# Transformer stages with top-2 expert mixtures, sparse top-k attention and cross attention

A Trainium2 kernel in raw Bass, and a series of changes to it. Each change is traced through the code, then its result is given.

The kernel runs six stages, `m0a`, `a0`, `m0b`, `m1a`, `a1` and `m1b`, over a residual `x` that stays in SBUF; SP loads it in and stores it at the end. Each compute engine queues the stages in that order through `run_all`, and a stage works in chunks of 512 columns or batches of 256, partly inside a `Fori` loop. PE writes matmuls and transposes into eight PSUM banks, ACT and DVE read the banks back and do elementwise work, and Pool computes the normalisation scales. One semaphore per kind of event counts finished tasks, and `wait(e, ev, n)` holds an engine until `n` of them are done. While a stage runs its last chunk, `ahead` queues the first tasks of the next stage beside it, so `bank[0]` and buffers such as `vb` and `s2b` pass from stage to stage under explicit counts.

## The inputs

The reference program's inputs, by name, type and shape:

~~~text
L0_attn_x: float32 [8, 256, 128]
L0_attn_Wq: float32 [128, 128]
L0_attn_bq: float32 [128]
L0_attn_Wk: float32 [128, 128]
L0_attn_bk: float32 [128]
L0_attn_Wv: float32 [128, 128]
L0_attn_bv: float32 [128]
L0_attn_Wo: float32 [128, 128]
L0_attn_bo: float32 [128]
L0_attn_Wd: float32 [64, 64]
L0_attn_bd: float32 [64]
L0_attn_Wg: float32 [64, 128]
L0_attn_bg: float32 [64]
L0_attn_Wgp: float32 [128, 64]
L0_attn_bgp: float32 [128]
L0_ffn_gate_w: float32 [128, 8]
L0_ffn_dense_1_w: float32 [8, 512, 128]
L0_ffn_dense_1_b: float32 [8, 512]
L0_ffn_dense_2_w: float32 [8, 128, 256]
L0_ffn_dense_2_b: float32 [8, 128]
L1_attn_source_embedding: float32 [256, 128]
L1_attn_value_embedding: float32 [256, 128]
L1_attn_Wq: float32 [128, 1024]
L1_attn_bq: float32 [1024]
L1_attn_Wk: float32 [128, 1024]
L1_attn_bk: float32 [1024]
L1_attn_Wv: float32 [128, 1024]
L1_attn_bv: float32 [1024]
L1_attn_Wo: float32 [1024, 128]
L1_attn_bo: float32 [128]
L1_attn_ln_g: float32 [128]
L1_attn_ln_b: float32 [128]
L1_ffn_W1: float32 [8, 256, 128]
L1_ffn_b1: float32 [8, 256]
L1_ffn_W2: float32 [8, 128, 256]
L1_ffn_b2: float32 [8, 128]
L1_ffn_Wg: float32 [8, 128]
L1_ffn_bg: float32 [8]
~~~

## The kernel

This version passes the check below. Parts that the changes do not touch are left out, as marked.

~~~python
from contextlib import ExitStack
import numpy as np
import concourse.bass as bass
from concourse import mybir
P = 128
F32 = mybir.dt.float32
BF16 = mybir.dt.bfloat16
U32 = mybir.dt.uint32
ALU = mybir.AluOpType
ACT = mybir.ActivationFunctionType
B, S, D = 8, 256, 128
T = B * S
NT = T // P
CT = 4
CN = CT * P
NC = NT // CT
E = 8
NSTAGES = 6
PARTS = 3
AHEAD = 3
ALPHA, LIMIT = 1.702, 9.0
LN_EPS, LN_EPS2 = 1e-5, 1e-12
H0, DH0 = 8, 16
TOPK = max(int(S * 0.1), 1)
ROUNDS = -(-TOPK // 8)
H1, DH1 = 16, 64
FB = H1 // 2
# ... lines 28 to 42 left out
PKB, NB = fields(("identb", P), ("sel", E * P), ("blkT", FB // 2 * P))
class Chain:
    def __init__(self, eng, sem, base, met):
        self.eng, self.sem, self.base, self.n, self.met = eng, sem, base, 0, met
    def __call__(self, ins):
        self.n += 1
        ins.then_inc(self.sem, 1)
        alone(self.eng, self.sem, self.base + self.n, self.met)
def wait(eng, ev, n):
    if not isinstance(n, int) or n > 0:
        eng.wait_ge(ev, n + 1)
# ... lines 54 to 60 left out
def build(nc, packed, packed_b, x_in, out):
    ctx = ExitStack()
    with ctx:
        def sb(name, cols, dt=F32, rows=P):
            return ctx.enter_context(nc.sbuf_tensor(name, [rows, cols], dt))
        def sem(name):
            return ctx.enter_context(nc.semaphore(name))
        counted = []
        def events(stage, names):
            made = {n: sem(f"{stage}_{n}") for n in names}
            counted.extend(made.values())
            return made
        bank = [ctx.enter_context(nc.psum_tensor(f"bank{i}", [P, CN], F32)) for i in range(8)]
# ... lines 74 to 78 left out
        where.update({k: (pkb, a, b) for k, (a, b) in PKB.items()})
        def cst(name, a=0, b=None, rows=slice(0, P)):
            t, lo, hi = where[name]
            return t[rows, lo + a:hi if b is None else lo + b]
# ... lines 83 to 108 left out
        class Moe:
# ... lines 110 to 117 left out
            PREP_LINKS = 12
            def dve_norm(self, e, c):
                g = self.base + c
                if isinstance(c, int) and c == 0:
# ... lines 122 to 129 left out
                i.then_inc(self.ev["mv"], 1)
            def pool_rstd(self, e, c):
                g = self.base + c
                alone(e, self.ev["mv"], g + 1, s_const)
                e.tensor_scalar(rstd[:, CT:2 * CT], mv[:, 1:2 * CT:2], LN_EPS, None, ALU.add).then_inc(self.ev["ve"], 1)
                wait(e, self.ev["ve"], g + 1)
                e.tensor_tensor(rstd[:, 0:CT], rstd[:, CT:2 * CT], mhalf[:, 0:CT], ALU.pow).then_inc(self.ev["rstd"], 1)
            def dve_xn(self, e, c):
                g = self.base + c
                wait(e, self.ev["rstd"], g + 1)
# ... lines 140 to 143 left out
                i.then_inc(self.ev["xn"], 1)
            def pe_T(self, e, c):
                g = self.base + c
                wait(e, self.ev["xn"], g + 1)
# ... lines 148 to 152 left out
            def act_xnT(self, e, c):
                g = self.base + c
                wait(e, self.ev["T"], g + 1)
                e.activation(xnT[:, bass.ds(c * CN, CN)], bank[0][:, :], ACT.Copy).then_inc(self.ev["xnT"], 1)
            def pe_LT(self, e, c):
                g = self.base + c
                wait(e, self.ev["xnT"], g + 1)
                e.matmul(bank[0][0:E, :], cst(self.k + "_gw"), xnT[:, bass.ds(c * CN, CN)],
                         start=True, stop=True).then_inc(self.ev["LT"], 1)
            def act_lgT(self, e, c):
                g = self.base + c
                wait(e, self.ev["LT"], g + 1)
                bias = cst(self.k + "_gb", rows=slice(0, E))
                e.activation(lgT[:, :], bank[0][0:E, :], ACT.Identity, bias=bias).then_inc(self.ev["lgT"], 1)
            def pe_LG(self, e, c):
# ... lines 168 to 172 left out
                i.then_inc(self.ev["LG"], 1)
            def dve_top2(self, e, c):
                g = self.base + c
                m = small
# ... lines 177 to 187 left out
            def act_th(self, e, c):
                g = self.base + c
                wait(e, self.ev["dif"], g + 1)
                e.activation(small["th"][:, :], small["dif"][:, :], ACT.Tanh, scale=0.5).then_inc(self.ev["th"], 1)
            def dve_comb(self, e, c):
                g = self.base + c
                m, ch = small, self.ch
                ids = midx[:, :].rearrange("p (t k) -> p t k", k=8)
                for k in range(2):
                    i = e.tensor_copy(m["idf"][:, k * CT:k * CT + CT], ids[:, :, k])
                ch(i)
                wait(e, self.ev["th"], g + 1)
                e.tensor_scalar(m["pw"][:, 0:CT], m["th"][:, :], 0.5, 0.5, ALU.mult, ALU.add)
                e.tensor_scalar(m["pw"][:, CT:2 * CT], m["th"][:, :], -0.5, 0.5, ALU.mult, ALU.add)
                def bc(a):
                    return a.unsqueeze(2).to_broadcast([P, 2 * CT, E])
                def wide(a):
                    return a.rearrange("p (k e) -> p k e", e=E)
                ch(e.tensor_tensor(wide(m["eq"][:, :]), wide(cst("iota")), bc(m["idf"][:, :]), ALU.is_equal))
                ch(e.tensor_tensor(wide(m["eq"][:, :]), wide(m["eq"][:, :]), bc(m["pw"][:, :]), ALU.mult))
                ch(e.tensor_tensor(m["comb"][:, :], m["eq"][:, 0:CT * E], m["eq"][:, CT * E:], ALU.add))
                part = comb3[:, :].rearrange("p (t k e) -> p t k e", k=PARTS, e=E)
                f = m["comb"][:, :].rearrange("p (t e) -> p t e", e=E)
                r = m["rest"][:, :].rearrange("p (t e) -> p t e", e=E)
                wait(e, self.ev["CT"], g)
                ch(e.tensor_copy(part[:, :, 0, :], f))
                ch(e.tensor_tensor(r, f, part[:, :, 0, :], ALU.subtract))
                ch(e.tensor_copy(part[:, :, 1, :], r))
                ch(e.tensor_tensor(r, r, part[:, :, 1, :], ALU.subtract))
                ch(e.tensor_copy(part[:, :, 2, :], r))
                e.sem_inc(self.ev["c3"], 1)
                assert ch.n == self.PREP_LINKS, ch.n
            def pe_CT(self, e, c):
                g = self.base + c
                wait(e, self.ev["c3"], g + 1)
                to = bank[0][:, :].bitcast(BF16)
                for t in range(CT):
                    i = e.transpose(to[0:PARTS * E, t * P:t * P + P], comb3[:, t * PARTS * E:(t + 1) * PARTS * E],
                                    cst("identb"))
                i.then_inc(self.ev["CT"], 1)
            def act_cT(self, e, c):
                g = self.base + c
                wait(e, self.ev["CT"], g + 1)
                e.activation(combT[:, bass.ds(c * CN, CN)], bank[0][:, :].bitcast(BF16)[0:PARTS * E, 0:CN],
                             ACT.Copy).then_inc(self.ev["cT"], 1)
            HOOKS = dict(
                dve={0: dve_norm, 1: dve_xn, 6: dve_top2, 8: dve_comb},
                pool={0: pool_rstd},
                pe={2: pe_T, 4: pe_LT, 5: pe_LG, 11: pe_CT},
                act={2: act_xnT, 4: act_lgT, 7: act_th, 11: act_cT})
            def hooks(self, which, e, u, c, nxt):
                if self.beside:
                    self.beside(which, e, u)
                if nxt is not None and u in self.HOOKS[which]:
                    self.HOOKS[which][u](self, e, nxt)
            def first(self, which, e, pos):
                if pos in self.HOOKS[which]:
                    self.HOOKS[which][pos](self, e, 0)
            def before(self, c, u, k):
                return (self.base + c) * 2 * E + (u - k if u < AHEAD else max(u - k, 0))
            def pe_first(self, e, c, u):
                g = self.base + c
                if u == 0:
                    wait(e, self.ev["xnT"], g + 1)
                wait(e, self.ev["s2"] if self.glu else self.ev["sg"], self.before(c, u, 1))
                xc = xnT[:, bass.ds(c * CN, CN)]
                if self.glu:
# ... lines 255 to 279 left out
            def act_unit(self, e, c, u):
                wait(e, self.ev["h"], (self.base + c) * 2 * E + u + 1)
                wait(e, self.ev["s2"], self.before(c, u, 1))
                o = sg[:, (u % 2) * CN:(u % 2 + 1) * CN]
                if self.glu:
# ... lines 285 to 288 left out
            def dve_h(self, e, c, u, ahead=True):
                wait(e, self.ev["s2"], (self.base + c) * 2 * E + u + 1)
                wait(e, self.ev["y"], self.before(c, u, 3) if ahead else (self.base + c) * 2 * E)
                e.scalar_tensor_tensor(out=hb[:, (u % 4) * CN:(u % 4 + 1) * CN], in0=vb[:, (u % 2) * CN:(u % 2 + 1) * CN],
                                       scalar=1.0 - LIMIT, in1=s2b[:, (u % 2) * CN:(u % 2 + 1) * CN],
                                       op0=ALU.max, op1=ALU.mult).then_inc(self.hbuf, 1)
            def dve_unit(self, e, c, u, last):
# ... lines 296 to 304 left out
                if self.glu:
                    e.scalar_tensor_tensor(out=s2b[:, q], in0=sg[:, q], scalar=SILU_MAX, in1=cb,
                                           op0=ALU.min, op1=ALU.mult).then_inc(self.ev["s2"], 1)
                    if last is not None:
                        self.dve_h(e, *last)
                else:
                    wait(e, self.ev["y"], self.before(c, u, 3))
                    e.tensor_tensor(hb[:, (u % 4) * CN:(u % 4 + 1) * CN], sg[:, q], cb, ALU.mult).then_inc(self.ev["s2"], 1)
            def rotated(self, c, nxt):
                own = [(c, u) for u in range(AHEAD, 2 * E)]
                return own + ([(nxt, u) for u in range(AHEAD)] if nxt is not None else [None] * AHEAD)
# ... lines 316 to 325 left out
            def pe_both(self, e, c, u):
                self.pe_first(e, c, u)
                if u % 2 == 0:
                    self.pe_comb(e, c, u // 2)
# ... lines 330 to 374 left out
            def pool_chunk(self, e, c, nxt):
                for u in range(2 * E):
                    self.hooks("pool", e, u, c, nxt)
                    if self.beside:
                        self.beside("pool", e, u + 0.5)
            def run(self, which, e, start, ahead, bank0_free):
                self.beside, self.bank0_free = None, bank0_free
                start(which, e)
                self.start(which, e)
                chunk = dict(pe=self.pe_chunk, act=self.act_chunk, dve=self.dve_chunk, pool=self.pool_chunk)[which]
                if self is m1a:
                    self.beside = a1.keys
                    chunk(e, 0, 1)
                    self.beside = None
                with e.Fori(1 if self is m1a else 0, NC - 1) as c:
                    chunk(e, c, c + 1)
                self.beside = ahead
                chunk(e, NC - 1, None)
        class Sparse:
            PAIRS = H0 // 2
            STEPS = 2 * PAIRS
            TK = 2 * (2 * ROUNDS - 1)
            SCALE = DH0 ** -0.5
            def __init__(self, name, x_ready):
                self.x_ready = x_ready
                self.ev = events(name, ("st", "mv", "ve", "rstd", "xn", "T", "xT", "q", "qe", "k", "ke", "V", "Ve", "th", "gs", "gp",
                          "gate", "S", "c", "tk", "nm", "e", "mk", "p", "PT", "pT", "PV", "den", "nrm", "aT", "aTe",
                          "ds", "mi", "mx", "o", "x"))
            def dve_norm(self, e, b, p):
                self.x_ready(e, b, p)
                for t in range(2):
# ... lines 406 to 410 left out
                i.then_inc(self.ev["mv"], 1)
            def pool_rstd(self, e, b, p):
                alone(e, self.ev["mv"], b + 1, s_const)
                e.tensor_scalar(rstd[:, CT:CT + 2], mv[:, 1:4:2], LN_EPS, None, ALU.add).then_inc(self.ev["ve"], 1)
                wait(e, self.ev["ve"], b + 1)
                e.tensor_tensor(rstd[:, 0:2], rstd[:, CT:CT + 2], mhalf[:, 0:2], ALU.pow).then_inc(self.ev["rstd"], 1)
            def dve_xn(self, e, b, p):
                wait(e, self.ev["rstd"], b + 1)
                wait(e, self.ev["T"], b)
# ... lines 420 to 422 left out
                i.then_inc(self.ev["xn"], 1)
            def pe_T(self, e, b, p):
                wait(e, self.ev["xn"], b + 1)
                wait(e, self.ev["gate"], b)
                for t in range(2):
                    i = e.transpose(bank[0][:, t * P:t * P + P], xn[:, t * P:t * P + P], cst("ident"))
                i.then_inc(self.ev["T"], 1)
            def act_xT(self, e, b, p):
                wait(e, self.ev["T"], b + 1)
                e.activation(axT[:, :], bank[0][:, 0:S], ACT.Copy, accum_out=xsum[:, :]).then_inc(self.ev["xT"], 1)
            def pe_q(self, e, b, p):
                wait(e, self.ev["xT"], b + 1)
                for n in range(2):
                    i = e.matmul(bank[0][:, n * S:n * S + S], cst("a0_wq", n * P, n * P + P), axT[:, :], start=True, stop=True)
                i.then_inc(self.ev["q"], 1)
# ... lines 438 to 459 left out
            def act_th(self, e, b, p):
                wait(e, self.ev["V"], b + 1)
                e.activation(gsm[:, 0:1], bank[0][0:64, S:S + 1], ACT.Tanh, bias=bgh[:, :], scale=0.5 / S).then_inc(self.ev["th"], 1)
            def dve_Ve(self, e, b, p):
                wait(e, self.ev["th"], b + 1)
                wait(e, self.ev["PV"], b * self.STEPS - self.STEPS if not isinstance(b, int) else max(b - 1, 0) * self.STEPS)
                for t in range(2):
                    e.tensor_tensor(V0[p][:, :].rearrange("p (t h d) -> p t h d", t=2, h=H0)[:, t, :, 0:DH0],
# ... lines 468 to 470 left out
            def pe_gp(self, e, b, p):
                alone(e, self.ev["Ve"], b + 1, s_const)
                e.matmul(bank[0][:, 0:1], cst("a0_wgp", rows=slice(0, 64)), gsm[:, 1:2], start=True, stop=True).then_inc(self.ev["gp"], 1)
            def dve_gate(self, e, b, p):
                wait(e, self.ev["gp"], b + 1)
# ... lines 476 to 537 left out
            def act_e(self, e, A, a):
                wait(e, self.ev["nm"], A + 1)
                if not (isinstance(A, int) and A < 2):
                    wait(e, self.ev["p"], A - 1)
                for n in range(2):
                    i = e.activation(eS[:, ((a % 2) * 2 + n) * S:((a % 2) * 2 + n + 1) * S],
                                     sS[:, (a % 4) * 2 * S + n * S:(a % 4) * 2 * S + n * S + S], ACT.Exp,
                                     bias=negm[:, (a % 2) * 2 + n:(a % 2) * 2 + n + 1], scale=self.SCALE)
                i.then_inc(self.ev["e"], 1)
# ... lines 547 to 559 left out
            def pe_PV(self, e, A, a):
                p, g, m = a // self.STEPS % 2, a // self.PAIRS % 2, a % self.PAIRS
                W = DH0 + 1
# ... lines 563 to 574 left out
            def dve_nrm(self, e, b, g):
                W = DH0 + 1
# ... lines 577 to 590 left out
            def act_aT(self, e, b, p):
                wait(e, self.ev["aT"], b + 1)
                e.activation(aT[:, :], bank[1][:, 0:S], ACT.Copy).then_inc(self.ev["aTe"], 1)
            def pe_ds(self, e, b, p):
                wait(e, self.ev["aTe"], b + 1)
                e.matmul(bank[1][:, 0:S], cst("a0_wd"), aT[:, :], start=True, stop=True).then_inc(self.ev["ds"], 1)
# ... lines 597 to 610 left out
            def dve_x(self, e, b, p):
                wait(e, self.ev["o"], b + 1)
                xb = x[:, bass.ds(b * S, S)]
                e.tensor_tensor(xb, bank[1][:, 0:S], xb, ALU.add).then_inc(self.ev["x"], 1)
            def batch(self, A, a):
                return A // self.STEPS if isinstance(A, int) else self.b_of(A, a)
            TASKS = dict(
# ... lines 618 to 627 left out
            def step(self, which, e, b, a, first=False, final=False):
                r = a % self.STEPS
                A = b * self.STEPS + r
                self.b_of = lambda A_, a_: b + (a_ // self.STEPS - a // self.STEPS)
                def at(n):
                    if first and r + n < 0 or final and r + n >= self.STEPS:
                        return None
                    return A + n, a + n
                def call(f, n):
                    if at(n) is not None:
                        f(e, *at(n))
# ... lines 639 to 673 left out
            def run(self, which, e, start, ahead, bank0_free):
                start(which, e)
                self.ahead = ahead
                for A in range(2):
                    if which == "pe":
                        self.pe_S(e, A, A)
                    if which == "act":
                        self.act_c(e, A, A)
                N_ = self.STEPS
                for r in range(N_):
                    self.step(which, e, 0, r, first=True)
                with e.Fori(0, (B - 2) // 2) as i:
                    for a in range(N_, 3 * N_):
                        self.step(which, e, 2 * i + a // N_, a)
                for r in range(N_):
                    self.step(which, e, B - 1, N_ + r, final=True)
                if which == "pe":
                    A = B * N_
                    self.pe_PT(e, A - 1, 2 * N_ - 1)
                    for n in (2, 1):
                        self.pe_PV(e, A - n, 2 * N_ - n)
                    self.pe_aT(e, B - 1, 1), self.pe_ds(e, B - 1, 1), self.pe_o(e, B - 1, 1)
                elif which == "act":
                    self.act_pT(e, B * N_ - 1, 2 * N_ - 1)
                    self.act_aT(e, B - 1, 1)
                elif which == "dve":
                    self.dve_nrm(e, B - 1, 1), self.dve_mix(e, B - 1, 1), self.dve_x(e, B - 1, 1)
# ... lines 701 to 708 left out
        def each_block(task, first, apart=1):
            return [(first + apart * f, task, f) for f in range(FB // 2)]
        class Cross:
            G = FB // 2
            base = 0
            def __init__(self, name, x_ready):
                self.x_ready = x_ready
                self.ev = events(name, ("st", "mv", "ve", "rstd", "xn", "T", "xT", "q", "rr", "mn", "ex", "eq", "sq", "ss", "sse", "ri", "sp", "rT",
                          "rp", "rb", "qn", "S", "e", "PV", "de", "den", "nrm", "O", "z", "z2", "st2", "mv2", "ve2",
                          "rstd2", "x", "V", "Ve", "keep"))
            def dve_norm(self, e, c):
                self.x_ready(e, c)
                for t in range(CT):
# ... lines 722 to 726 left out
                i.then_inc(self.ev["mv"], 1)
            def pool_rstd(self, e, c):
                alone(e, self.ev["mv"], c + 1, s_const)
                e.tensor_scalar(rstd[:, CT:2 * CT], mv[:, 1:2 * CT:2], LN_EPS, None, ALU.add).then_inc(self.ev["ve"], 1)
                wait(e, self.ev["ve"], c + 1)
                e.tensor_tensor(rstd[:, 0:CT], rstd[:, CT:2 * CT], mhalf[:, 0:CT], ALU.pow).then_inc(self.ev["rstd"], 1)
            def dve_xn(self, e, c):
                wait(e, self.ev["rstd"], c + 1)
                wait(e, self.ev["T"], c)
# ... lines 736 to 739 left out
                i.then_inc(self.ev["xn"], 1)
            def pe_T(self, e, c):
                wait(e, self.ev["xn"], c + 1)
                wait(e, self.ev["xT"], c)
                for t in range(CT):
                    i = e.transpose(bank[0][:, t * P:t * P + P], xn[:, t * P:t * P + P], cst("ident"))
                i.then_inc(self.ev["T"], 1)
            def act_xT(self, e, c):
                wait(e, self.ev["T"], c + 1)
                e.activation(xnT[:, bass.ds(c * CN, CN)], bank[0][:, :], ACT.Copy).then_inc(self.ev["xT"], 1)
            def to(self, u, f):
                f += self.G * u.g
                return u.to[:, f * u.N:f * u.N + u.N]
            def pe_q(self, e, u, f):
                if u.w == "q" and u.g == 0 and f == 0:
                    wait(e, self.ev["xT"], u.c + 1)
                wait(e, self.ev["mn"], self.G * u.n + f)
                if f == 0:
                    wait(e, self.ev["qn"], self.G * u.n)
                f += self.G * u.g
                e.matmul(bank[6][:, 0:u.N], cst("a1_w" + u.w, f * P, f * P + P), u.src, start=True, stop=True).then_inc(self.ev["q"], 1)
            def act_relu(self, e, u, f):
                F = f + self.G * u.g
                wait(e, self.ev["q"], self.G * u.n + f + 1)
                wait(e, self.ev["eq"], self.G * u.n + max(f - 1, 0))
                e.activation(rrb[:, (f % 2) * CN:(f % 2) * CN + u.N], bank[6][:, 0:u.N], ACT.Relu,
                             bias=cst("a1_b" + u.w, F, F + 1)).then_inc(self.ev["rr"], 1)
            def dve_min(self, e, u, f):
                F = f + self.G * u.g
                wait(e, self.ev["rr"], self.G * u.n + f + 1)
                wait(e, self.ev["eq"], self.G * u.n + max(f - 1, 0))
                e.tensor_scalar(exb[:, (f % 2) * CN:(f % 2) * CN + u.N], bank[6][:, 0:u.N], cst("a1_b" + u.w, F, F + 1),
                                0.0, ALU.add, ALU.min).then_inc(self.ev["mn"], 1)
            def act_ex(self, e, u, f):
                wait(e, self.ev["mn"], self.G * u.n + f + 1)
                b = slice((f % 2) * CN, (f % 2) * CN + u.N)
                e.activation(exb[:, b], exb[:, b], ACT.Exp).then_inc(self.ev["ex"], 1)
            def dve_elu(self, e, u, f):
                b = slice((f % 2) * CN, (f % 2) * CN + u.N)
                if u.w == "q" and f == 0:
                    v = 2 * H1 * u.c - H1 + H1 * u.g
                    wait(e, self.ev["S"], max(v, 0) if isinstance(v, int) else v)
                wait(e, self.ev["ex"], self.G * u.n + f + 1)
                e.scalar_tensor_tensor(out=self.to(u, f), in0=exb[:, b], scalar=-1.0, in1=rrb[:, b],
                                       op0=ALU.add, op1=ALU.add).then_inc(self.ev["eq"], 1)
            def act_sq(self, e, u, f):
                wait(e, self.ev["eq"], self.G * u.n + f + 1)
                wait(e, self.ev["ss"], self.G * u.n + max(f - 1, 0))
                e.activation(sqb[:, (f % 2) * CN:(f % 2) * CN + u.N], self.to(u, f), ACT.Square).then_inc(self.ev["sq"], 1)
# ... lines 789 to 794 left out
            def act_sse(self, e, u):
                wait(e, self.ev["ss"], self.G * u.n + self.G)
                wait(e, self.ev["ri"], u.n)
                e.activation(ssb[:, 0:u.N // P * FB], bank[7][:, 0:u.N // P * FB], ACT.Copy).then_inc(self.ev["sse"], 1)
# ... lines 799 to 803 left out
            def dve_split(self, e, u):
                ch = Chain(e, self.ev["sp"], u.n * 5, s_const)
                n = u.N // P
                part = rp3[:, 0:n * PARTS * FB].rearrange("p (t k h) -> p t k h", k=PARTS, h=FB)
                r = rib[:, 0:n * FB].rearrange("p (t h) -> p t h", h=FB)
                wait(e, self.ev["ri"], u.n + 1)
                wait(e, self.ev["rT"], u.n)
                for k in range(PARTS):
                    ch(e.tensor_copy(part[:, :, k, :], r))
                    if k < PARTS - 1:
                        ch(e.tensor_tensor(r, r, part[:, :, k, :], ALU.subtract))
            def pe_rT(self, e, u):
                wait(e, self.ev["sp"], u.n * 5 + 5)
                to = bank[7][:, :].bitcast(BF16)
                for t in range(u.N // P):
                    i = e.transpose(to[0:PARTS * FB, t * P:t * P + P], rp3[:, t * PARTS * FB:(t + 1) * PARTS * FB], cst("identb"))
                i.then_inc(self.ev["rT"], 1)
            def act_rT(self, e, u):
                wait(e, self.ev["rT"], u.n + 1)
                wait(e, self.ev["rb"], self.G * u.n)
                e.activation(rp[:, 0:u.N], bank[7][:, :].bitcast(BF16)[0:PARTS * FB, 0:u.N], ACT.Copy).then_inc(self.ev["rp"], 1)
            def pe_rb(self, e, u, f):
                wait(e, self.ev["rp"], u.n + 1)
                wait(e, self.ev["qn"], self.G * u.n + max(f - 1, 0))
                e.matmul(bank[6 + f % 2][:, 0:u.N], cst("blkT", f * P, f * P + P, slice(0, PARTS * FB)), rp[:, 0:u.N],
                         start=True, stop=True).then_inc(self.ev["rb"], 1)
            def dve_qn(self, e, u, f):
                wait(e, self.ev["rb"], self.G * u.n + f + 1)
                e.tensor_tensor(self.to(u, f), bank[6 + f % 2][:, 0:u.N], self.to(u, f), ALU.mult).then_inc(self.ev["qn"], 1)
            def pe_V(self, e, n):
                t, half = n // 2, n % 2
                wait(e, self.ev["Ve"], max(n - 1, 0))
                e.matmul(bank[6 + half][:, :], cst("a1_val", t * P, t * P + P), cst("a1_wv", half * CN, half * CN + CN),
                         start=True, stop=True).then_inc(self.ev["V"], 1)
            def dve_V(self, e, n):
                t, half = n // 2, n % 2
                wait(e, self.ev["V"], n + 1)
# ... lines 841 to 844 left out
            def pe_S(self, e, c, h):
                r, f = slice(64 * (h % 2), 64 * (h % 2) + 64), h // 2
                if h % 2 == 0:
                    wait(e, self.ev["qn"], FB * (c + 1) + f + 1)
                for t in range(2):
                    wait(e, self.ev["e"], 2 * (c * H1 + h) + t - 1 if h else 2 * c * H1)
                    e.matmul(bank[2 + t][:, :], kn[r, f * S + t * P:f * S + t * P + P], qn[r, f * CN:f * CN + CN],
                             start=True, stop=True).then_inc(self.ev["S"], 1)
            def act_e(self, e, c, h):
                for t in range(2):
                    wait(e, self.ev["S"], 2 * (c * H1 + h) + t + 1)
                    wait(e, self.ev["PV"], c * H1 + h - 1)
                    e.activation(AT[:, ((h % 2) * 2 + t) * CN:((h % 2) * 2 + t + 1) * CN], bank[2 + t][:, :], ACT.Exp,
                                 scale=DH1 ** -0.5).then_inc(self.ev["e"], 1)
# ... lines 859 to 868 left out
            def act_cp(self, e, c, h):
                f = h // 2
                own, other = (slice(0, 64), slice(64, P)) if h % 2 == 0 else (slice(64, P), slice(0, 64))
                q = slice((f % 2) * CN, (f % 2 + 1) * CN)
                wait(e, self.ev["PV"], c * H1 + h + 1)
                wait(e, self.ev["O"], FB * c + f - 1)
                e.activation(denb[own, q], bank[4 + h % 2][other, :], ACT.Copy)
                e.activation(ctxb[own, q], bank[4 + h % 2][own, :], ACT.Copy).then_inc(self.ev["de"], 1)
            def dve_rec(self, e, c, f):
                q = slice((f % 2) * CN, (f % 2 + 1) * CN)
                wait(e, self.ev["de"], c * H1 + 2 * f + 2)
                e.reciprocal(denb[:, q], denb[:, q]).then_inc(self.ev["den"], 1)
            def dve_nrm(self, e, c, f):
                q = slice((f % 2) * CN, (f % 2 + 1) * CN)
                wait(e, self.ev["den"], FB * c + f + 1)
                e.tensor_tensor(ctxb[:, q], ctxb[:, q], denb[:, q], ALU.mult).then_inc(self.ev["nrm"], 1)
            def pe_O(self, e, c, f):
                if f == 0:
                    wait(e, self.ev["z"], c)
                    e.matmul(bank[1][:, :], cst("ones", rows=slice(0, 1)), cst("a1_bo", rows=slice(0, 1)), start=True, stop=False)
                wait(e, self.ev["nrm"], FB * c + f + 1)
                for q in range(CT):
                    i = e.matmul(bank[1][:, q * P:q * P + P], ctxb[:, (f % 2) * CN + q * P:(f % 2) * CN + q * P + P],
                                 cst("a1_wo", f * P, f * P + P), start=False, stop=f == FB - 1 and q == CT - 1)
                i.then_inc(self.ev["O"], 1)
# ... lines 894 to 906 left out
            def pool_end(self, e, c):
                zz = z[:, :].rearrange("p (q d) -> p q d", q=CT)
                def row(name):
                    return cst(name).unsqueeze(1).to_broadcast([P, CT, D])
# ... lines 911 to 916 left out
                ch(e.tensor_tensor(zz, zz, row("a1_g"), ALU.mult))
                ch(e.tensor_tensor(zz, zz, row("a1_b"), ALU.add))
                xc = x[:, bass.ds(c * CN, CN)]
                ch(e.tensor_tensor(xc, xc, z[:, :], ALU.add))
                e.sem_inc(self.ev["x"], 1)
            def pool_keep(self, e, c):
                alone(e, self.ev["xn"], c + 1, s_const)
                alone(e, self.ev["z"], c, s_const)
                e.tensor_copy(tkeep[:, :], xn[:, :]).then_inc(self.ev["keep"], 1)
            def pool_tail(self, e, c):
                alone(e, self.ev["mv2"], c + 1, s_const)
                e.tensor_scalar(rstd2[:, CT:2 * CT], mv2[:, 1:2 * CT:2], LN_EPS2, None, ALU.add).then_inc(self.ev["ve2"], 1)
                wait(e, self.ev["ve2"], c + 1)
                e.tensor_tensor(rstd2[:, 0:CT], rstd2[:, CT:2 * CT], mhalf[:, 0:CT], ALU.pow).then_inc(self.ev["rstd2"], 1)
            UNIT = dict(
                pe=each_block(pe_q, 0) + [(2, pe_ss, 0), (2, pe_ss, 1), (3, pe_ss, 2), (4, pe_ss, 3), (6, pe_rT)] + each_block(pe_rb, 7, 0),
                act=[(7, act_rT), (5, act_sse)] + each_block(act_ex, 1) + each_block(act_relu, 0) + each_block(act_sq, 1),
                dve=[(6, dve_split)] + each_block(dve_elu, 1) + each_block(dve_min, 0) + each_block(dve_qn, 7, 0),
                pool=[(5, pool_ri)])
            NORM = dict(pe=[(5, pe_T)], act=[(5, act_xT)], dve=[(3, dve_norm), (4, dve_xn)], pool=[(3, pool_rstd)])
            def unit(self, which, e, u, k, of=slice(None)):
                for at, task, *f in [t for t in self.UNIT[which] if t[0] == k][of]:
                    task(self, e, u, *f)
            def norm(self, which, e, c, k):
                for at, task in self.NORM[which]:
                    if at == k:
                        task(self, e, c)
            def step(self, which, e, c, h, nxt, last=None):
                half, k = h // 8, h % 8
                u = Unit(nxt if half else c, 1 - half) if half == 0 or nxt is not None else None
                def beside(of=slice(None)):
                    if u is not None:
                        self.unit(which, e, u, k, of)
                if which == "pe":
                    if k < 7:
                        self.pe_S(e, c, h + 1)
                        if k < 4:
                            beside(slice(0, 1))
                        self.pe_PV(e, c, h)
                        if h == 1 and last is not None:
                            self.pe_O(e, last, FB - 1)
                        beside(slice(1 if k < 4 else 0, None))
                    else:
                        self.pe_PV(e, c, h)
                        beside(slice(0, 2))
                        if half == 0:
                            self.pe_S(e, c, h + 1)
                        elif nxt is not None:
                            self.pe_S(e, nxt, 0)
                        beside(slice(2, None))
                    if h % 2 == 0 and h > 2:
                        self.pe_O(e, c, h // 2 - 2)
                    elif h == 0 and last is not None:
                        self.pe_O(e, last, FB - 2)
                elif which == "act":
                    self.act_e(e, c, h)
                    if k == 5:
                        beside()
                    if h > 0:
                        self.act_cp(e, c, h - 1)
                    elif last is not None:
                        self.act_cp(e, last, H1 - 1)
                    if k != 5:
                        beside()
                elif which == "dve":
                    n = 1 if 0 < k < 7 else 0
                    pair = (c, h // 2 - 1) if h > 0 else (last, FB - 1)
                    beside(slice(0, n))
                    if h % 2 == 0 and pair[0] is not None:
                        self.dve_rec(e, *pair)
                    beside(slice(n, None))
                    if h % 2 == 0 and pair[0] is not None:
                        self.dve_nrm(e, *pair)
                    if h == 2 and last is not None:
                        self.dve_tail(e, last)
                else:
                    beside()
                if half == 0 and nxt is not None:
                    self.norm(which, e, nxt, k)
# ... lines 996 to 998 left out
            def chunk(self, which, e, c, nxt):
                if which == "pool":
                    self.pool_keep(e, c)
                for h in range(3, H1):
# ... lines 1003 to 1011 left out
                elif which == "dve":
                    self.dve_rec(e, c, FB - 1)
                    self.dve_nrm(e, c, FB - 1)
                    self.dve_tail(e, c)
                if which == "pool":
                    self.pool_tail(e, c)
                    self.pool_end(e, c)
            def keys(self, which, e, pos):
                for n in (0, 1) if pos == 0 else (2, 3) if pos == 1 else ():
                    if which == "pe":
                        self.pe_V(e, n)
                    elif which == "dve":
                        self.dve_V(e, n)
                if pos == 1 and which in ("pe", "act"):
                    wait(e, self.ev["Ve"], 4)
                n = int(2 * (pos - 1.5))
                if 0 <= n < 28 and n % 14 % 2 == 0 or n in (13, 27):
                    self.unit(which, e, Unit(None, n // 14), 7 if n % 14 == 13 else n % 14 // 2)
            def first(self, which, e, pos):
                if pos == 0 and which == "dve":
                    wait(e, ms["T"], m1a.base + NC)
                for k in range(8):
                    if pos == k - 3:
                        self.norm(which, e, 0, k)
                    if pos == 3 + 1.5 * k:
                        self.unit(which, e, Unit(0, 0), k)
            def run(self, which, e, start, ahead, bank0_free):
                start(which, e)
                self.ahead = ahead
                if which == "pe":
                    self.pe_S(e, 0, 0)
                for h in range(3):
                    self.step(which, e, 0, h, None)
                with e.Fori(0, NC - 1) as c:
                    self.chunk(which, e, c, c + 1)
                self.chunk(which, e, NC - 1, None)
        kn = sb("kn", FB * S)
        qn = sb("qn", FB * CN)
        exb = sb("exb", 2 * CN)
        rrb, sqb = vb, s2b
        ssb = sb("ssb", CT * FB)
        rib = sb("rib", CT * FB)
        rp3 = sb("rp3", CT * PARTS * FB, BF16)
        rp = sb("rp", CN, BF16, PARTS * FB)
        VO = sb("VO", 2 * FB * 3 * DH1)
        AT = hb
# ... lines 1058 to 1078 left out
        SILU_MAX = float(ALPHA * LIMIT / (1.0 + np.exp(-ALPHA * LIMIT)))
# ... lines 1080 to 1092 left out
        def exact_b2(ch, e, k, f):
# ... lines 1094 to 1096 left out
            for n in range(PARTS):
                ch(e.tensor_copy(p[:, n * D:n * D + D], b2r[r, :]))
                if n < PARTS - 1:
                    ch(e.tensor_tensor(b2r[r, :], b2r[r, :], p[:, n * D:n * D + D], ALU.subtract))
        def setup_late(e):
# ... lines 1102 to 1106 left out
                e.memset(v[:, DH0::DH0 + 1], 1.0)
            e.memset(VO[:, :].rearrange("p (f s d) -> p f s d", s=3, d=DH1)[:, :, 1, :], 1.0)
            ch(e.tensor_scalar(bgh[:, :], cst("a0_bg", rows=slice(0, 64)), 0.5, None, ALU.mult))
            e.sem_inc(s_const, 1)
        def after(stage):
            return lambda e, c: wait(e, stage.ev["x"], stage.base + c + 1)
        ms = events("moe", ("st", "mv", "ve", "rstd", "xn", "T", "xnT", "LT", "lgT", "LG", "dif", "th", "c3",
                                           "CT", "cT", "h", "cb", "sg", "s2", "hb", "y", "ye", "yt", "x", "dv"))
        def a0_done(which, e):
            wait(e, a0.ev["gate"] if which == "pe" else a0.ev["T"], B)
        def a1_done(which, e):
            if which == "pe":
                wait(e, a1.ev["xT"], NC)
            else:
                wait(e, a1.ev["keep"], NC)
                wait(e, a1.ev["T"], NC)
        def a0_x_ready(e, b, p):
            if isinstance(b, int) and b == 0:
                wait(e, m0a.ev["x"], m0a.base + 1)
                wait(e, ms["T"], m0a.base + NC)
            else:
                wait(e, m0a.ev["x"], m0a.base + NC)
        m0a = Moe("swiglu", lambda e, c: e.wait_ge(s_x0[int(not isinstance(c, int) or c > 0)], 16), ms, 0)
        a0 = Sparse("a0", a0_x_ready)
        m0b = Moe("swiglu", lambda e, c: wait(e, a0.ev["x"], 2 if isinstance(c, int) and c == 0 else B), ms, 1, a0_done)
        m1a = Moe("relu", after(m0b), ms, 2)
        a1 = Cross("a1", after(m1a))
        m1b = Moe("relu", after(a1), ms, 3, a1_done)
        stages = [m0a, a0, m0b, m1a, a1, m1b][:NSTAGES]
        last = stages[-1]
        def run_all(which, e):
            for n, stage in enumerate(stages):
                def start(which, e, n=n):
                    if n == 0:
                        for pos in range(16):
                            stages[0].first(which, e, pos)
                    elif stages[n - 1] is a0:
                        wait(e, a0.ev["x"], B)
                    elif stages[n - 1] is a1:
                        wait(e, a1.ev["z"], NC)
                    elif stage is m1a:
                        wait(e, ms["hb"], stage.base * 2 * E)
                    elif which != "pool":
                        wait(e, stages[n - 1].ev["x"], stages[n - 1].base + NC)
                def ahead(which, e, pos, n=n):
                    if n == 0 and which == "dve" and pos == 0:
                        setup_late(e)
                    if n + 1 < len(stages):
                        stages[n + 1].first(which, e, pos)
                def bank0_free(e, n=n):
                    if n + 1 < len(stages) and stages[n + 1] is a0:
                        wait(e, a0.ev["gate"], 1)
                    elif n + 1 < len(stages) and stages[n + 1] is a1:
                        wait(e, a1.ev["xT"], 1)
                stage.run(which, e, start, ahead, bank0_free)
        block = ctx.enter_context(nc.Block())
        xv = x_in.rearrange("b (t p) d -> p (b t) d", p=P)
        @block.sync
        def _(e):
            e.dma_start(pk[0][:, :], packed[0]).then_inc(s_ld[0], 16)
            def load_x(n, a, b):
                e.dma_start(x[:, a * D:b * D].rearrange("p (t d) -> p t d", d=D), xv[:, a:b, :]).then_inc(s_x0[n], 16)
            load_x(0, 0, CT)
            e.dma_start(pkb[:, :], packed_b).then_inc(s_ld[5], 16)
            for n in range(4):
                e.dma_start(pk[1][:, n * (N1 // 4):(n + 1) * (N1 // 4)], packed[1][:, n * (N1 // 4):(n + 1) * (N1 // 4)]).then_inc(s_w[n], 16)
# ... lines 1173 to 1176 left out
            e.wait_ge(s_start, 1)
            wait(e, last.ev["x"], B if last is a0 else last.base + NC)
            e.dma_start(out.rearrange("b (t p) d -> p (b t) d", p=P), x[:, :].rearrange("p (t d) -> p t d", d=D)).then_inc(s_out, 16)
            e.wait_ge(s_out, 16)
# ... lines 1181 to 1188 left out
        def _(e):
            e.wait_ge(s_start, 1)
            e.wait_ge(s_const, 2)
            run_all("act", e)
        @block.vector
        def _(e):
            e.wait_ge(s_start, 1)
            setup_dve(e)
            run_all("dve", e)
# ... lines 1198 to 1210 left out
def kernel(**inputs):
# ... lines 1212 to 1216 left out
    def rows(v):
        return np.broadcast_to(v.reshape(1, -1), (P, v.size))
    def cols(v, n=P):
        return v.reshape(-1, n).T
    def heads(w):
        o = np.zeros((w.shape[1], 8, 32), np.float32)
        o[:, :, :DH0] = w.T.reshape(w.shape[1], 8, DH0)
        return o
# ... lines 1225 to 1266 left out
    def arg(name, a):
        arrays[name] = np.ascontiguousarray(a)
        return nc.dram_tensor(name, a.shape, mybir.dt.from_np(a.dtype), kind="ExternalInput").ap()
# ... lines 1270 to 1273 left out
    out = nc.dram_tensor("out", (B, S, D), F32, kind="ExternalOutput").ap()
# ... lines 1275 to 1278 left out
~~~

## The check

Each version is built for the chip and then run in the instruction-level simulator with its race detector on. The run must end, and the outputs must be finite and agree with the reference within bounds. A version can fail by a data race (a PSUM bank conflict among them), a semaphore race, a deadlock, NaN or inf, wrong values, a read of memory that it has not written, or a refusal by the build. The simulator fills memory that was never written with NaN and refuses most reads of bytes that still belong to an earlier tile.

## Change 1, to the kernel above

~~~diff
--- before.py
+++ after.py
@@ -206,6 +206,9 @@
                 ch(e.tensor_tensor(wide(m["eq"][:, :]), wide(cst("iota")), bc(m["idf"][:, :]), ALU.is_equal))
                 ch(e.tensor_tensor(wide(m["eq"][:, :]), wide(m["eq"][:, :]), bc(m["pw"][:, :]), ALU.mult))
                 ch(e.tensor_tensor(m["comb"][:, :], m["eq"][:, 0:CT * E], m["eq"][:, CT * E:], ALU.add))
+            def dve_parts(self, e, c):
+                g = self.base + c
+                m, ch = small, self.ch
                 part = comb3[:, :].rearrange("p (t k e) -> p t k e", k=PARTS, e=E)
                 f = m["comb"][:, :].rearrange("p (t e) -> p t e", e=E)
                 r = m["rest"][:, :].rearrange("p (t e) -> p t e", e=E)
@@ -231,7 +234,7 @@
                 e.activation(combT[:, bass.ds(c * CN, CN)], bank[0][:, :].bitcast(BF16)[0:PARTS * E, 0:CN],
                              ACT.Copy).then_inc(self.ev["cT"], 1)
             HOOKS = dict(
-                dve={0: dve_norm, 1: dve_xn, 6: dve_top2, 8: dve_comb},
+                dve={0: dve_norm, 1: dve_xn, 6: dve_top2, 8: dve_comb, 9: dve_parts},
                 pool={0: pool_rstd},
                 pe={2: pe_T, 4: pe_LT, 5: pe_LG, 11: pe_CT},
                 act={2: act_xnT, 4: act_lgT, 7: act_th, 11: act_cT})
@@ -933,7 +936,7 @@
                 act=[(7, act_rT), (5, act_sse)] + each_block(act_ex, 1) + each_block(act_relu, 0) + each_block(act_sq, 1),
                 dve=[(6, dve_split)] + each_block(dve_elu, 1) + each_block(dve_min, 0) + each_block(dve_qn, 7, 0),
                 pool=[(5, pool_ri)])
-            NORM = dict(pe=[(5, pe_T)], act=[(5, act_xT)], dve=[(3, dve_norm), (4, dve_xn)], pool=[(3, pool_rstd)])
+            NORM = dict(pe=[(5, pe_T)], act=[(6, act_xT)], dve=[(3, dve_norm), (4, dve_xn)], pool=[(3, pool_rstd)])
             def unit(self, which, e, u, k, of=slice(None)):
                 for at, task, *f in [t for t in self.UNIT[which] if t[0] == k][of]:
                     task(self, e, u, *f)
@@ -970,14 +973,11 @@
                         self.pe_O(e, last, FB - 2)
                 elif which == "act":
                     self.act_e(e, c, h)
-                    if k == 5:
-                        beside()
                     if h > 0:
                         self.act_cp(e, c, h - 1)
                     elif last is not None:
                         self.act_cp(e, last, H1 - 1)
-                    if k != 5:
-                        beside()
+                    beside()
                 elif which == "dve":
                     n = 1 if 0 < k < 7 else 0
                     pair = (c, h // 2 - 1) if h > 0 else (last, FB - 1)
~~~

The change splits the end of `dve_comb` into `dve_parts` at position 9, moves `act_xT` to position 6 in `NORM`, and always runs ACT's `beside()` after `act_cp`. Two things are to be checked: whether `Cross.first` queues `act_xT` on ACT ahead of any `act_relu` whose `q` depends on `xT`, and whether `dve_parts` continues the `self.ch` count and posts `c3` before `pe_CT` needs it.

At `pos` 3 the loop in `Cross.first` meets two conditions. Iteration `k` 0 satisfies `if pos == 3 + 1.5 * k:` and queues `act_relu` for `Unit(0, 0)`, `f` 0. Iteration `k` 6 satisfies `if pos == k - 3:` and queues `act_xT` behind it; ACT's queue is strict FIFO, as the Trainium skill's PSUM page states. `act_relu` waits for a ninth `q`: the two key units post four each, and `pe_q` of `Unit(0, 0)` posts the next. That `pe_q` has `u.g == 0` and `f == 0`, so it waits for one `xT`, which `act_xT` of chunk 0 posts. ACT holds at 8 of 9 `q`, PE at 0 of 1 `xT`, and the missing `xT` lies behind the waiting `act_relu`.

`dve_parts` takes the same `self.ch`: four links in `dve_comb` and five here are the nine of the undivided function. `c3` is posted at position 9 and awaited by `pe_CT` at 11. That place holds, but ACT and PE never leave their circle.

Verdict: it deadlocks.

Result: the version deadlocked.

~~~text
DeadlockException: Deadlock detected!
simulate(): machine quiescent with 5 timeline(s) still parked — deadlock:
  Core 0: ACT waits for PE, PE waits for ACT.
  The program has branches, so an instruction said to be still to come may never run.
  Core 0: ACT is stuck at I-2057 (EventSemaphore, just before kernel.py:768): a1_q (Sem184) is 9 and must be >= 10. PE I-9200 (Matmult, kernel.py:763) would add 1, but comes 1 instruction after I-9199, where PE is stuck; 15 more instructions would add to it.
  Core 0: PE is stuck at I-9199 (EventSemaphore, just before kernel.py:763): a1_xT (Sem183) is 1 and must be >= 2. ACT I-2060 (Activation, kernel.py:752) would add 1, but comes 2 instructions after I-2057, where ACT is stuck; 1 more instruction would add to it.
[cut]
~~~

## Change 2, to the kernel above

This one passes the check and is taken as given; a later change starts from it.

~~~diff
--- before.py
+++ after.py
@@ -206,6 +206,9 @@
                 ch(e.tensor_tensor(wide(m["eq"][:, :]), wide(cst("iota")), bc(m["idf"][:, :]), ALU.is_equal))
                 ch(e.tensor_tensor(wide(m["eq"][:, :]), wide(m["eq"][:, :]), bc(m["pw"][:, :]), ALU.mult))
                 ch(e.tensor_tensor(m["comb"][:, :], m["eq"][:, 0:CT * E], m["eq"][:, CT * E:], ALU.add))
+            def dve_parts(self, e, c):
+                g = self.base + c
+                m, ch = small, self.ch
                 part = comb3[:, :].rearrange("p (t k e) -> p t k e", k=PARTS, e=E)
                 f = m["comb"][:, :].rearrange("p (t e) -> p t e", e=E)
                 r = m["rest"][:, :].rearrange("p (t e) -> p t e", e=E)
@@ -231,7 +234,7 @@
                 e.activation(combT[:, bass.ds(c * CN, CN)], bank[0][:, :].bitcast(BF16)[0:PARTS * E, 0:CN],
                              ACT.Copy).then_inc(self.ev["cT"], 1)
             HOOKS = dict(
-                dve={0: dve_norm, 1: dve_xn, 6: dve_top2, 8: dve_comb},
+                dve={0: dve_norm, 1: dve_xn, 6: dve_top2, 8: dve_comb, 9: dve_parts},
                 pool={0: pool_rstd},
                 pe={2: pe_T, 4: pe_LT, 5: pe_LG, 11: pe_CT},
                 act={2: act_xnT, 4: act_lgT, 7: act_th, 11: act_cT})
@@ -933,7 +936,7 @@
                 act=[(7, act_rT), (5, act_sse)] + each_block(act_ex, 1) + each_block(act_relu, 0) + each_block(act_sq, 1),
                 dve=[(6, dve_split)] + each_block(dve_elu, 1) + each_block(dve_min, 0) + each_block(dve_qn, 7, 0),
                 pool=[(5, pool_ri)])
-            NORM = dict(pe=[(5, pe_T)], act=[(5, act_xT)], dve=[(3, dve_norm), (4, dve_xn)], pool=[(3, pool_rstd)])
+            NORM = dict(pe=[(5, pe_T)], act=[(6, act_xT)], dve=[(3, dve_norm), (4, dve_xn)], pool=[(3, pool_rstd)])
             def unit(self, which, e, u, k, of=slice(None)):
                 for at, task, *f in [t for t in self.UNIT[which] if t[0] == k][of]:
                     task(self, e, u, *f)
@@ -970,14 +973,11 @@
                         self.pe_O(e, last, FB - 2)
                 elif which == "act":
                     self.act_e(e, c, h)
-                    if k == 5:
-                        beside()
                     if h > 0:
                         self.act_cp(e, c, h - 1)
                     elif last is not None:
                         self.act_cp(e, last, H1 - 1)
-                    if k != 5:
-                        beside()
+                    beside()
                 elif which == "dve":
                     n = 1 if 0 < k < 7 else 0
                     pair = (c, h // 2 - 1) if h > 0 else (last, FB - 1)
@@ -1033,6 +1033,7 @@
                 for k in range(8):
                     if pos == k - 3:
                         self.norm(which, e, 0, k)
+                for k in range(8):
                     if pos == 3 + 1.5 * k:
                         self.unit(which, e, Unit(0, 0), k)
             def run(self, which, e, start, ahead, bank0_free):
@@ -1116,7 +1117,7 @@
             wait(e, a0.ev["gate"] if which == "pe" else a0.ev["T"], B)
         def a1_done(which, e):
             if which == "pe":
-                wait(e, a1.ev["xT"], NC)
+                wait(e, a1.ev["qn"], FB // 2 * (2 + 2 * NC))
             else:
                 wait(e, a1.ev["keep"], NC)
                 wait(e, a1.ev["T"], NC)
@@ -1132,7 +1133,7 @@
         m1a = Moe("relu", after(m0b), ms, 2)
         a1 = Cross("a1", after(m1a))
         m1b = Moe("relu", after(a1), ms, 3, a1_done)
-        stages = [m0a, a0, m0b, m1a, a1, m1b][:NSTAGES]
+        stages = [m0a, a0, m0b, m1a, a1, m1b]
         last = stages[-1]
         def run_all(which, e):
             for n, stage in enumerate(stages):
@@ -1145,7 +1146,7 @@
                     elif stages[n - 1] is a1:
                         wait(e, a1.ev["z"], NC)
                     elif stage is m1a:
-                        wait(e, ms["hb"], stage.base * 2 * E)
+                        wait(e, ms["s2"], stage.base * 2 * E)
                     elif which != "pool":
                         wait(e, stages[n - 1].ev["x"], stages[n - 1].base + NC)
                 def ahead(which, e, pos, n=n):
@@ -1157,7 +1158,7 @@
                     if n + 1 < len(stages) and stages[n + 1] is a0:
                         wait(e, a0.ev["gate"], 1)
                     elif n + 1 < len(stages) and stages[n + 1] is a1:
-                        wait(e, a1.ev["xT"], 1)
+                        wait(e, a1.ev["qn"], 3 * FB // 2)
                 stage.run(which, e, start, ahead, bank0_free)
         block = ctx.enter_context(nc.Block())
         xv = x_in.rearrange("b (t p) d -> p (b t) d", p=P)
~~~

## Change 3, on top of change 2

~~~diff
--- before.py
+++ after.py
@@ -1117,7 +1117,7 @@
             wait(e, a0.ev["gate"] if which == "pe" else a0.ev["T"], B)
         def a1_done(which, e):
             if which == "pe":
-                wait(e, a1.ev["qn"], FB // 2 * (2 + 2 * NC))
+                wait(e, a1.ev["xT"], NC)
             else:
                 wait(e, a1.ev["keep"], NC)
                 wait(e, a1.ev["T"], NC)
@@ -1133,7 +1133,7 @@
         m1a = Moe("relu", after(m0b), ms, 2)
         a1 = Cross("a1", after(m1a))
         m1b = Moe("relu", after(a1), ms, 3, a1_done)
-        stages = [m0a, a0, m0b, m1a, a1, m1b]
+        stages = [m0a, a0, m0b, m1a, a1, m1b][:NSTAGES]
         last = stages[-1]
         def run_all(which, e):
             for n, stage in enumerate(stages):
@@ -1146,7 +1146,7 @@
                     elif stages[n - 1] is a1:
                         wait(e, a1.ev["z"], NC)
                     elif stage is m1a:
-                        wait(e, ms["s2"], stage.base * 2 * E)
+                        wait(e, ms["hb"], stage.base * 2 * E)
                     elif which != "pool":
                         wait(e, stages[n - 1].ev["x"], stages[n - 1].base + NC)
                 def ahead(which, e, pos, n=n):
@@ -1158,7 +1158,7 @@
                     if n + 1 < len(stages) and stages[n + 1] is a0:
                         wait(e, a0.ev["gate"], 1)
                     elif n + 1 < len(stages) and stages[n + 1] is a1:
-                        wait(e, a1.ev["qn"], 3 * FB // 2)
+                        wait(e, a1.ev["xT"], 1)
                 stage.run(which, e, start, ahead, bank0_free)
         block = ctx.enter_context(nc.Block())
         xv = x_in.rearrange("b (t p) d -> p (b t) d", p=P)
~~~

The change returns the waits in `a1_done` and `bank0_free` from `qn` to `xT`, returns the wait before `m1a` from `s2` to `hb`, and restores the `[:NSTAGES]` slice. Two things are to be checked: whether the `xT` counts cover `a1`'s last use of `bank[0]` before PE reuses it, and whether the `hb` count is reached and covers `dve_h`'s last reads of `vb` and `s2b`.

`pe_T` of chunk `c` fills `bank[0]` after `xT` reaches `c`; `act_xT` copies it out after `T` reaches `c + 1` and posts `xT`. One `xT`, as in `bank0_free`, means that chunk 0's transposes and their reader are done, and `NC` = 4, as in `a1_done`, that all four pairs are. `pe_q` writes `bank[6]`, `pe_rb` banks 6 and 7. As for reaching the counts, `pe_q` of `Unit(0, 0)` and `Unit(3, 0)` wait for one and four `xT` themselves. The 12 and 40 `qn` awaited in the version it starts from therefore imply them, and PE passes the new waits no later.

`dve_h` reads `vb` and `s2b` and posts `hb` through `self.hbuf`, once per unit. Two `swiglu` stages of 4 chunks of 16 units give 128, which is `stage.base * 2 * E`. The last `dve_h` waits for `s2` and `y` counts of `m0b`, queued ahead of `m1a`'s start. So `a1.keys` writes `rrb, sqb = vb, s2b` after the last read. With `NSTAGES = 6` the slice keeps all six stages.

Verdict: it passes the check.

Result: the version passed the check.

## Change 4, to the kernel above

~~~diff
--- before.py
+++ after.py
@@ -762,13 +762,13 @@
                 F = f + self.G * u.g
                 wait(e, self.ev["q"], self.G * u.n + f + 1)
                 wait(e, self.ev["eq"], self.G * u.n + max(f - 1, 0))
-                e.activation(rrb[:, (f % 2) * CN:(f % 2) * CN + u.N], bank[6][:, 0:u.N], ACT.Relu,
+                e.activation(rrb[:, (f % 2) * CN:(f % 2) * CN + u.N], bank[0][:, 0:u.N], ACT.Relu,
                              bias=cst("a1_b" + u.w, F, F + 1)).then_inc(self.ev["rr"], 1)
             def dve_min(self, e, u, f):
                 F = f + self.G * u.g
                 wait(e, self.ev["rr"], self.G * u.n + f + 1)
                 wait(e, self.ev["eq"], self.G * u.n + max(f - 1, 0))
-                e.tensor_scalar(exb[:, (f % 2) * CN:(f % 2) * CN + u.N], bank[6][:, 0:u.N], cst("a1_b" + u.w, F, F + 1),
+                e.tensor_scalar(exb[:, (f % 2) * CN:(f % 2) * CN + u.N], bank[0][:, 0:u.N], cst("a1_b" + u.w, F, F + 1),
                                 0.0, ALU.add, ALU.min).then_inc(self.ev["mn"], 1)
             def act_ex(self, e, u, f):
                 wait(e, self.ev["mn"], self.G * u.n + f + 1)
@@ -825,7 +825,9 @@
             def pe_rb(self, e, u, f):
                 wait(e, self.ev["rp"], u.n + 1)
                 wait(e, self.ev["qn"], self.G * u.n + max(f - 1, 0))
-                e.matmul(bank[6 + f % 2][:, 0:u.N], cst("blkT", f * P, f * P + P, slice(0, PARTS * FB)), rp[:, 0:u.N],
+                if f == 0 and u.g == 1 and u.w == "q" and not isinstance(u.c, int):
+                    wait(e, self.ev["xT"], u.c + 2)
+                e.matmul(bank[7 * (f % 2)][:, 0:u.N], cst("blkT", f * P, f * P + P, slice(0, PARTS * FB)), rp[:, 0:u.N],
                          start=True, stop=True).then_inc(self.ev["rb"], 1)
             def dve_qn(self, e, u, f):
                 wait(e, self.ev["rb"], self.G * u.n + f + 1)
~~~

The change makes `act_relu` and `dve_min` read `bank[0]`, makes `pe_rb` write `bank[7 * (f % 2)]`, and adds a conditional `xT` wait to `pe_rb`. Two things are to be checked: whether `act_relu`, `dve_min` and `dve_qn` read the same banks that `pe_q` and `pe_rb` write, and whether every use of `bank[0]` by these tasks is ordered against `pe_T` and `act_xT`.

`pe_q` still writes `bank[6][:, 0:u.N]`, while `act_relu` and `dve_min` now read `bank[0]`. `pe_rb` writes `bank[0]` for even `f`, and `dve_qn` still reads `bank[6 + f % 2]`. Writers and readers name different banks, except in `pe_rb` and `dve_qn` for odd `f`, so the values are wrong, but the outputs are compared after the run.

`m1a` runs its chunk 0 with `self.beside = a1.keys`. There `n = int(2 * (pos - 1.5))` puts `pe_q` and `act_relu` of the first key unit at position 1.5. At position 2 the hook `pe_T` of `m1a` transposes chunk 1 into `bank[0]`, which `act_xnT` reads after `T`. `act_relu` waits for one `q`, posted by a matmul ahead of `pe_T` in PE's queue, and for no `eq`; `pe_T` waits for `xn`, from `dve_xn` at position 1. The added `xT` wait asks `u.w == "q"` and sits in `pe_rb`. So PE writes and ACT reads `bank[0]` on all partitions unordered, which the Trainium skill's PSUM page calls a collision. It is met at the first key `act_relu`, before any output is compared.

Verdict: it fails with a data race.

Result: the version failed with a data race.

~~~text
PsumBankConflict: PSUM bank conflict (core 0): Activation READ(bank0) and the earlier PE WRITE(bank0) both use PSUM bank 0, partitions 0-31, and nothing orders them: the earlier instruction is PE instruction #1422 and engine Activation is only synchronized with PE instructions through #1417. Two engines may not access one 2048-byte PSUM bank within the same 32-partition quadrant at the same time, reads included and whether or not their bytes overlap (here partitions 0-127 on PE and 0-127 on Activation): the bank is one single-ported RAM per partition and the hardware does not arbitrate. On trn2 the NEFF runs to completion and NRT reports TRAINIUM_NC_ERROR_TYPE_PSUM_COLLISION (NRT_EXEC_COMPLETED_WITH_ERR, code 1004), a colliding read can return corrupted data and a colliding Activation or DVE write is mostly dropped; measured for every pairing of a PE write, an Activation read or write and a DVE read or write in one block, clean across quadrants and across banks. Order the two with a semaphore wait, or put them on different banks. (neuron-cc's scheduler fences such pairs, in a pass concourse does not run; Tile serializes the accesses to each PSUM bank.)
[cut]
~~~
